# A change to a kernel

A Trainium2 kernel in Tile for eight cores. Each change is traced through the code before it is run; then its result is given, and at the end why.

## The inputs

From the reference program:

~~~python
kernel_name = 'mk_seq_postln_d1_jaxref_r4_5794e5'
~~~

The reference program's inputs, by name, type and shape, before any split over the cores:

~~~text
L0_attn_x: bfloat16 [16, 512, 256]
L0_attn_w_in: bfloat16 [768, 256]
L0_attn_w_out: bfloat16 [256, 256]
L0_ffn_wf: bfloat16 [256, 256]
L0_ffn_uf: bfloat16 [256, 256]
L0_ffn_bf: bfloat16 [256]
L0_ffn_wi: bfloat16 [256, 256]
L0_ffn_ui: bfloat16 [256, 256]
L0_ffn_bi: bfloat16 [256]
L0_ffn_wc: bfloat16 [256, 256]
L0_ffn_uc: bfloat16 [256, 256]
L0_ffn_bc: bfloat16 [256]
L0_ffn_wo: bfloat16 [256, 256]
L0_ffn_uo: bfloat16 [256, 256]
L0_ffn_bo: bfloat16 [256]
L0_ffn_in_c: bfloat16 [256]
~~~

## The kernel

This version passes the check below.

~~~python
from concourse import mybir, bass
from concourse.libnrt import PhysicalAddress, get_dma_mask_from_physical, logical_to_physical_core_id
from concourse.kernels.custom_comms.operand import DstId, remote_transfer
AF = mybir.ActivationFunctionType
ALU = mybir.AluOpType
ET = mybir.EngineType
BF = mybir.dt.bfloat16
F32 = mybir.dt.float32
NB = 16
NP = 8
H = 16
POS = 64
N_WARM = 4
CHUNKS = [(i, i + 1) for i in range(NP)]
EARLY = 2
NV = 18
HALOS = NP + 1
def input_shard_spec():
    return {"L0_attn_x": (None, ("core_a", "core_b", "hbm"), None)}
def phys_of(logical, node):
    return logical_to_physical_core_id(logical, node, trn_type="TRN2")
def halo_sends(rank, base, node):
    me = phys_of(base + rank, node)
    legal = {o: get_dma_mask_from_physical(me, phys_of(base + (rank + o) % 8, node)) for o in (1, 2)}
    free, got = 0xFFFF, {}
    for o in sorted(legal, key=lambda o: bin(legal[o]).count("1")):
        mine = [e for e in range(16) if (legal[o] & free) >> e & 1][:4]
        for e in mine:
            free &= ~(1 << e)
        got[o] = (1 << mine[0] | 1 << mine[1], 1 << mine[2] | 1 << mine[3])
    return got
HALO_INCS = 8
def kernel(tc, ins, outs):
    nc = tc.nc
    V, S, G, T, Y = nc.vector, nc.scalar, nc.gpsimd, nc.tensor, nc.sync
    out = outs[0]
    x = ins["L0_attn_x"]
    with tc.sbuf_pool(name="const", bufs=1) as cp, tc.sbuf_pool(name="wts", bufs=1) as wp, \
            tc.sbuf_pool(name="big", bufs=1) as bp, tc.sbuf_pool(name="work", bufs=2) as kp:
        warm = cp.tile([128, 512], BF, name="warm")
        V.memset(warm[:], 0.0)
        x_c = bp.tile([128, NP, 256], BF, name="x_c")
        xp = x.rearrange("(n two) s e -> two s n e", two=2)
        def load_x(q, p0, p1):
            q.dma_start(out=x_c[:, p0:p1, :], in_=xp[:, :, p0:p1, :])
        w_in_n = wp.tile([128, 6, 256], BF, name="w_in_n")
        w_out_n = wp.tile([128, 2, 256], BF, name="w_out_n")
        w_in = ins["L0_attn_w_in"].rearrange("(c p) e -> p c e", p=128)
        Y.dma_start(out=w_in_n[:, 2:4], in_=w_in[:, 2:4])
        load_x(Y, 0, 2)
        for c in (4, 0):
            Y.dma_start(out=w_in_n[:, c:c + 2], in_=w_in[:, c:c + 2])
        wn = {nm: wp.tile([128, 2, 256], BF, name="n_" + nm) for nm in ("wf", "wi", "wc", "uf", "ui", "uc", "wo", "uo")}
        def load_w(q, nm):
            q.dma_start(out=wn[nm][:], in_=ins["L0_ffn_" + nm].rearrange("(c p) e -> p c e", p=128))
        load_x(Y, 2, 8)
        Y.dma_start(out=w_out_n[:], in_=ins["L0_attn_w_out"].rearrange("(c p) e -> p c e", p=128))
        for nm in ("wf", "wi", "wc", "uf", "ui", "uc"):
            load_w(Y, nm)
        bias_n = cp.tile([128, 128], BF, name="bias_n")
        V.memset(bias_n[:], 0.0)
        for i, k in enumerate(("bf", "bi", "bc")):
            Y.dma_start(out=bias_n[2 * i:2 * i + 2, :], in_=ins["L0_ffn_" + k].rearrange("(c p) -> c p", p=128))
        bo_n = cp.tile([128, 256], BF, name="bo_n")
        V.memset(bo_n[:], 0.0)
        Y.dma_start(out=bo_n[0:1], in_=ins["L0_ffn_bo"].rearrange("(o c) -> o c", o=1))
        c0_n = cp.tile([2, 128], BF, name="c0_n")
        Y.dma_start(out=c0_n[:], in_=ins["L0_ffn_in_c"].rearrange("(c p) -> c p", p=128))
        for nm in ("wo", "uo"):
            load_w(Y, nm)
        ident = cp.tile([128, 128], BF, name="ident")
        G.memset(ident[:], 0.0)
        G.affine_select(out=ident[:], in_=ident[:], compare_op=ALU.not_equal, fill=1.0, base=0,
                        pattern=[[-1, 128]], channel_multiplier=1)
        wrap = cp.tile([128, 8, 2], F32, name="wrap")
        V.memset(wrap[:], 1.0)
        V.memset(wrap[:, 7, :], 0.0)
        V.memset(wrap[:, 6, 1:2], 0.0)
        zf = cp.tile([128, 1, 2], F32, name="zf")
        dve_pid = nc.vector.partition_id()
        V.tensor_copy(zf[:], wrap[:, bass.ds(dve_pid, 1), :])
        jb = cp.tile([128, 1], F32, name="jb")
        for b in range(2):
            G.iota(jb[64 * b:64 * b + 64], pattern=[[0, 1]], base=0, channel_multiplier=1,
                   allow_small_or_imprecise_dtypes=True)
        slope = cp.tile([128, H], F32, name="slope")
        for h in range(H):
            G.memset(slope[:, h:h + 1], -(2.0 ** (-(h + 1) * 8.0 / H)))
        w_b = cp.tile([128, H], F32, name="w_b")
        G.tensor_scalar(w_b[:], slope[:], jb[:], None, ALU.mult)
        S.activation(w_b[:], w_b[:], AF.Exp)
        kA = bp.tile([128, NP, 2, 128], BF, name="kA")
        kB = bp.tile([128, NP, 2, 128], BF, name="kB")
        vA = bp.tile([128, NP, H, NV], BF, name="vA")
        vB = bp.tile([128, NP, H, NV], BF, name="vB")
        mask = cp.tile([128, 2, 64], BF, name="mask")
        G.memset(mask[:], 1.0)
        for b in range(2):
            r = slice(64 * b, 64 * b + 64)
            G.affine_select(out=mask[r, 0], in_=mask[r, 0], compare_op=ALU.is_ge, fill=0.0, base=0,
                            pattern=[[-1, 64]], channel_multiplier=1)
            G.affine_select(out=mask[r, 1], in_=mask[r, 1], compare_op=ALU.is_ge, fill=0.0, base=0,
                            pattern=[[1, 64]], channel_multiplier=-1)
        facA = cp.tile([128, H], F32, name="facA")
        facC = cp.tile([128, H], F32, name="facC")
        S.activation(facA[:], slope[:], AF.Exp, scale=-64.0)
        S.activation(facC[:], slope[:], AF.Exp, scale=64.0)
        w_c = cp.tile([128, H], F32, name="w_c")
        V.tensor_tensor(w_c[:], w_b[:], facC[:], ALU.mult)
        V.tensor_scalar(w_b[:], w_b[:], zf[:, 0, 0:1], None, ALU.mult)
        V.tensor_scalar(facA[:], facA[:], zf[:, 0, 1:2], None, ALU.mult)
        w_a = cp.tile([128, H], F32, name="w_a")
        V.tensor_tensor(w_a[:], w_b[:], facA[:], ALU.mult)
        v0 = bp.tile([128, NP, H, NV], BF, name="v0")
        v1 = bp.tile([128, NP, H, NV], BF, name="v1")
        vC = bp.tile([128, NP, H, NV], BF, name="vC")
        for t, w, i in ((v0, w_b, 0), (v1, w_a, 1), (vC, w_c, None)):
            if i is None:
                V.memset(t[:, :, :, 17], 1.0)
            else:
                V.tensor_copy(t[:, :, :, 17], zf[:, 0, i:i + 1].unsqueeze(2).broadcast_to([128, NP, H]))
            V.tensor_copy(t[:, :, :, 16], w[:].unsqueeze(1).broadcast_to([128, NP, H]))
        sel = cp.tile([128, 6, POS], BF, name="sel")
        row0 = cp.tile([128, 128], BF, name="row0")
        V.memset(row0[:], 0.0)
        V.memset(row0[0:1], 1.0)
        parity = cp.tile([128, 2], F32, name="parity")
        V.tensor_reduce(parity[:], ident[:].rearrange("p (g r d) -> p r g d", r=2, d=16), mybir.AxisListType.XY, ALU.add)
        nhalf = cp.tile([128, 8], F32, name="nhalf")
        V.memset(nhalf[:], -0.5)
        x1 = bp.tile([128, NP, 256], BF, name="x1")
        x1T = bp.tile([128, NP, 2, 128], BF, name="x1T")
        qT = bp.tile([128, NP, 4, 2, POS], BF, name="qT")
        kC = bp.tile([128, NP, 2, 128], BF, name="kC")
        rden = bp.tile([128, NP, 2, 8, 2], F32, name="rden")
        cst = [bp.tile([128, 2, POS], BF, name=f"cst{i}") for i in range(2)]
        pps = tc.psum_pool(name="ps", bufs=1)
        pp = pps.__enter__()
        small = ["m", 4]
        def mbank(dt, shape, name):
            return pp.tile(shape, dt, name=name, tag=small[0], bufs=small[1])
        def keep_warm(n):
            wu = mbank(F32, [128, 512], "warm")
            for _ in range(n):
                T.matmul(wu[:], warm[:, 0:128], warm[:], start=True, stop=True)
        wq = wp.tile([128, 2, 256], BF, name="wq")
        wk = wp.tile([128, 2, 256], BF, name="wk")
        wv = wp.tile([128, 2, 256], BF, name="wv")
        wo_t = wp.tile([128, 2, 256], BF, name="wo_t")
        def transposed(nat, c0):
            ps = mbank(BF, [128, 2, 256], "wps")
            for kc in range(2):
                for c in range(2):
                    T.transpose(ps[:, kc, c * 128:c * 128 + 128], nat[:, c0 + c, kc * 128:kc * 128 + 128], ident[:])
            return ps
        def prep_in(c, t, engine):
            ps = transposed(w_in_n, c)
            if c == 0:
                S.activation(t[:].rearrange("p c e -> p (c e)"), ps[:].rearrange("p c e -> p (c e)"), AF.Copy, scale=0.25)
            elif engine is V:
                V.tensor_copy(t[:], ps[:])
            else:
                S.copy(t[:].rearrange("p c e -> p (c e)"), ps[:].rearrange("p c e -> p (c e)"))
        wt = {}
        def prep(nm, scale, engine=V):
            ps = transposed(wn[nm], 0)
            t = wp.tile([128, 2, 256], BF, name="t_" + nm)
            if engine is V:
                V.tensor_scalar(t[:], ps[:], scale, None, ALU.mult)
            else:
                S.activation(t[:].rearrange("p c e -> p (c e)"), ps[:].rearrange("p c e -> p (c e)"), AF.Copy, scale=scale)
            wt[nm] = t
        SC = {"wf": 0.5, "wi": 0.5, "wc": 1.0, "uf": 0.25, "ui": 0.25, "uc": 0.5, "wo": 1.0, "uo": 0.5}
        live = {}
        def x_transposes(p, xs=None):
            xs = x_c[:, p, :] if xs is None else xs
            xps = mbank(BF, [128, 2, 128], "xps")
            for kc in range(2):
                T.transpose(xps[:, kc, :], xs[:, kc * 128:kc * 128 + 128], ident[:])
            xT = kp.tile([128, 2, 128], BF, name="xT")
            V.tensor_copy(xT[:], xps[:])
            live["xT", p] = xT
        def project_k(p):
            xT = live["xT", p]
            kps = mbank(F32, [128, 2, 128], "kps")
            for m in range(2):
                for kc in range(2):
                    T.matmul(kps[:, m, :], wk[:, kc, m * 128:m * 128 + 128], xT[:, kc, :], start=kc == 0, stop=kc == 1)
            S.copy(kC[:, p].rearrange("p m n -> p (m n)"), kps[:].rearrange("p m n -> p (m n)"))
        def project_v(p):
            xT = live["xT", p]
            vps = mbank(F32, [128, 256], "vps")
            for kc in range(2):
                T.matmul(vps[:], xT[:, kc, :], wv[:, kc, :], start=kc == 0, stop=kc == 1)
            if p == 0:
                vh = vps[:].rearrange("p (h d) -> p h d", d=16)
                for t, w in ((v0, w_b), (v1, w_a), (vC, w_c)):
                    V.tensor_tensor(t[:, p, :, 0:16], vh, w[:].unsqueeze(2).broadcast_to([128, H, 16]), ALU.mult)
                send(0, ((0, "k"), (NP, "v")))
                return
            vn = kp.tile([128, H, 16], BF, name="vn")
            S.copy(vn[:].rearrange("p h d -> p (h d)"), vps[:])
            for t, w in ((v0, w_b), (v1, w_a)):
                last = G.tensor_tensor(t[:, p, :, 0:16], vn[:], w[:].unsqueeze(2).broadcast_to([128, H, 16]), ALU.mult)
            with tc.issue_after(last.ins):
                send(p, ((p, "kv"),))
            G.tensor_tensor(vC[:, p, :, 0:16], vn[:], w_c[:].unsqueeze(2).broadcast_to([128, H, 16]), ALU.mult)
        def project_q(p):
            xT = live["xT", p]
            qps = mbank(F32, [128, 2, 128], "qps")
            for m in range(2):
                for kc in range(2):
                    T.matmul(qps[:, m, :], wq[:, kc, m * 128:m * 128 + 128], xT[:, kc, :], start=kc == 0, stop=kc == 1)
            qv = qT[:, p].rearrange("p (m r) b q -> p r m (b q)", r=2)
            S.activation(qv[:, 0], qps[:], AF.Copy, scale=parity[:, 0:1])
            live["q", p] = qv, qps
        def store_q(p):
            qv, qps = live.pop(("q", p))
            V.tensor_scalar(qv[:, 1], qps[:], parity[:, 1:2], None, ALU.mult)
        AC, B_ = (0, 1), (2,)
        ks = (kA, kC, kB)
        vs = (vA, vC, vB)
        def scores(p, g0, blocks):
            if g0 == 0 and blocks == AC:
                live["pT", p] = kp.tile([128, 4, 3, 2, 128], BF, name="pT")
            pT = live["pT", p]
            t = pp.tile([128, 2, 512], F32, name="sps", tag="so", bufs=2)
            tv = t[:, :, 0:256 * len(blocks)].rearrange("p i (j m n) -> p i j m n", m=2, n=128)
            for j, blk in enumerate(blocks):
                for m in range(2):
                    for b in range(2):
                        for i in range(2):
                            r = slice(32 * (g0 + i), 32 * (g0 + i) + 32)
                            T.matmul(tv[64 * b:64 * b + 64, i, j, m, :], ks[blk][r, p, m, b * 64:b * 64 + 64],
                                     qT[r, p, 2 * m:2 * m + 2, b, :], start=True, stop=True,
                                     skip_group_check=True, tile_position=(32 * (g0 + i), 64 * b))
            S.activation(pT[:, g0:g0 + 2, blocks[0]:blocks[-1] + 1].rearrange("p i j m n -> p i (j m n)"),
                         t[:, :, 0:256 * len(blocks)], AF.Exp)
        def hide(p, groups):
            pT = live["pT", p]
            if True:
                for g in groups:
                    pv = pT[:, g, 0:2].rearrange("p j m (r q) -> p j (m r) q", r=2)
                    (G if g == 3 and p < NP - 1 else V).tensor_tensor(pv, pv, mask[:].unsqueeze(2).broadcast_to([128, 2, 4, POS]), ALU.mult)
        def values(p):
            pT = live.pop(("pT", p))
            ops = pp.tile([128, 2, 512], F32, name="ops", tag="so", bufs=2)
            ov = ops[:, :, 0:8 * NV].rearrange("p b (hp c) -> p b hp c", c=NV)
            for hp in (0, 1, 4, 5, 2, 3, 6, 7):
                m, g = hp // 4, hp % 4
                for blk in range(3):
                    for b in range(2):
                        for par in range(2):
                            T.matmul(ov[64 * par:64 * par + 64, b, hp, :],
                                     pT[64 * b:64 * b + 64, g, blk, m, 64 * par:64 * par + 64],
                                     vs[blk][64 * b:64 * b + 64, p, 2 * hp + par, :],
                                     start=hp == 0 and blk == 0, stop=blk == 2,
                                     tile_position=(64 * b, 64 * par), skip_group_check=True)
            live["ops", p] = ov
        def normalize(p):
            ov = live.pop(("ops", p))
            o_n = kp.tile([128, 2, 8, 16], BF, name="o_n")
            V.reciprocal(rden[:, p], ov[:, :, :, 16:18])
            V.tensor_tensor(o_n[:], ov[:, :, :, 0:16], rden[:, p, :, :, 0:1].broadcast_to([128, 2, 8, 16]), ALU.mult)
            live["o_n", p] = o_n
        def o_transposes(p, engine=V):
            o_n = live.pop(("o_n", p))
            ops2 = mbank(BF, [128, 2, 128], "oTps")
            for b in range(2):
                T.transpose(ops2[:, b, :], o_n[:, b].rearrange("p h d -> p (h d)"), ident[:])
            oT = kp.tile([128, 2, 2, POS], BF, name="oT")
            if engine is V:
                V.tensor_copy(oT[:].rearrange("p r b q -> p b r q"), ops2[:].rearrange("p b (r q) -> p b r q", r=2))
            else:
                S.copy(oT[:].rearrange("p r b q -> p b r q"), ops2[:].rearrange("p b (r q) -> p b r q", r=2))
            live["oT", p] = oT
        def out_project(p, xs=None):
            oT = live.pop(("oT", p))
            yps = mbank(F32, [128, 256], "yps")
            T.matmul(yps[:], ident[:], x_c[:, p, :] if xs is None else xs, start=True, stop=False)
            for par in range(2):
                T.matmul(yps[:], oT[:, par].rearrange("p b q -> p (b q)"), wo_t[:, par, :], start=False, stop=par == 1)
            live["yps", p] = yps
        def norm_stats(p):
            yps = live["yps", p]
            st6 = kp.tile([128, 6], F32, name="st6")
            V.bn_stats(st6[:], yps[:])
            mv = kp.tile([128, 2], F32, name="mv")
            V.bn_aggr(mv[:], st6[:])
            live["mv", p] = mv
            rs = kp.tile([128, 1], F32, name="rs")
            G.tensor_scalar(rs[:], mv[:, 1:2], 1e-5, None, ALU.add)
            G.tensor_tensor(rs[:], rs[:], nhalf[:, 0:1], ALU.pow)
            live["rs", p] = rs
        def norm_apply(p, dst=None):
            yps, mv, rs = (live.pop((k, p)) for k in ("yps", "mv", "rs"))
            V.tensor_scalar(x1[:, p, :] if dst is None else dst, yps[:], mv[:, 0:1], rs[:], ALU.subtract, ALU.mult)
        def x1_transposes(p, src=None, dst=None, engine=V):
            src, dst = (x1[:, p, :], x1T[:, p]) if src is None else (src, dst)
            x1ps = mbank(BF, [128, 2, 128], "x1ps")
            for kc in range(2):
                T.transpose(x1ps[:, kc, :], src[:, kc * 128:kc * 128 + 128], ident[:])
            if engine is V:
                V.tensor_copy(dst, x1ps[:])
            else:
                S.copy(dst.rearrange("p k c -> p (k c)"), x1ps[:].rearrange("p k c -> p (k c)"))
        cd = kp.tile([128, 2, 2, POS], BF, name="cd")
        def scan_x(t, xt=None, fill=0):
            p, b = t // 2, t % 2
            xt = x1T[:, p] if xt is None else xt
            bank = mbank(F32, [128, 8, POS], "zp")
            zp = bank[:, 0:6]
            for _ in range(fill):
                T.matmul(bank[:, 6:8].rearrange("p c q -> p (c q)"), warm[:, 0:128], warm[:, 0:128], start=True, stop=True, skip_group_check=True)
            T.matmul(zp.rearrange("p c q -> p (c q)"), bias_n[:], sel[:].rearrange("p c q -> p (c q)"), start=True, stop=False,
                     skip_group_check=True)
            for c in range(6):
                nm = ("f", "i", "c")[c // 2]
                m = c % 2
                for kc in range(2):
                    T.matmul(zp[:, c, :], wt["w" + nm][:, kc, m * 128:m * 128 + 128], xt[:, kc, b * 64:b * 64 + 64],
                             start=False, stop=False, skip_group_check=True)
            live["zp", t] = zp
        def scan_u(t):
            zp = live.pop(("zp", t))
            src, dst = cst[t % 2], cst[(t + 1) % 2]
            for c in range(6):
                nm = ("f", "i", "c")[c // 2]
                m = c % 2
                for kc in range(2):
                    T.matmul(zp[:, c, :], wt["u" + nm][:, kc, m * 128:m * 128 + 128], src[:, kc, :],
                             start=False, stop=kc == 1, skip_group_check=True)
            th = kp.tile([128, 6, POS], BF, name="th")
            S.activation(th[:].rearrange("p c q -> p (c q)"), zp.rearrange("p c q -> p (c q)"), AF.Tanh)
            live["th", t] = th
        def scan_c(t):
            th = live.pop(("th", t))
            src, dst = cst[t % 2], cst[(t + 1) % 2]
            a = kp.tile([128, 2, POS], F32, name="a")
            V.scalar_tensor_tensor(a[:], th[:, 0:2], 1.0, src[:], ALU.add, ALU.mult)
            g = kp.tile([128, 2, POS], F32, name="g")
            V.scalar_tensor_tensor(g[:], th[:, 2:4], 1.0, th[:, 4:6], ALU.add, ALU.mult)
            V.scalar_tensor_tensor(dst[:], a[:], 0.5, g[:], ALU.mult, ALU.add)
        half = {nm: wp.tile([128, 2, 256], BF, name="h_" + nm) for nm in ("uf", "ui", "uc", "uo")}
        def halve(nm):
            V.tensor_scalar(half[nm][:], wt[nm][:], 0.5, None, ALU.mult)
        def last_bias(t):
            z = pp.tile([128, 2, 512], F32, name="z2", tag="so", bufs=2)
            zs = {0: mbank(F32, [128, 128], "z1")[:], 1: z[:, 0, 0:256]}
            T.matmul(zs[1], bias_n[:], sel[:, 2:6].rearrange("p c q -> p (c q)"), start=True, stop=False, skip_group_check=True)
            T.matmul(zs[0], bias_n[:], sel[:, 0:2].rearrange("p c q -> p (c q)"), start=True, stop=False, skip_group_check=True)
            live["z2", t] = z, zs
        def last_x(t):
            p, b = t // 2, t % 2
            for c in range(2, 8):
                step_mm(t, c % 6, "w", wt, x1T[:, p, :, b * 64:b * 64 + 64], False)
        def step_mm(t, c, kind, table, src, stop):
            zs = live["z2", t][1]
            dst = zs[0][:, c * POS:c * POS + POS] if c < 2 else zs[1][:, (c - 2) * POS:(c - 1) * POS]
            m = c % 2
            for kc in range(2):
                T.matmul(dst, table[kind + ("f", "i", "c")[c // 2]][:, kc, m * 128:m * 128 + 128], src[:, kc],
                         start=False, stop=stop and kc == 1, skip_group_check=True)
        def last_u(t, operands):
            for table, src in operands[:-1]:
                for c in range(2, 8):
                    step_mm(t, c % 6, "u", table, src, False)
            table, src = operands[-1]
            z, zs = live["z2", t]
            thi = kp.tile([128, 4, POS], BF, name="thi")
            thf = kp.tile([128, 2, POS], BF, name="thf")
            for c in range(2, 6):
                step_mm(t, c, "u", table, src, True)
            S.activation(thi[:].rearrange("p c q -> p (c q)"), zs[1], AF.Tanh)
            for c in range(2):
                step_mm(t, c, "u", table, src, True)
            S.activation(thf[:].rearrange("p c q -> p (c q)"), zs[0], AF.Tanh)
            live.pop(("z2", t))
            live["th2", t] = thi, thf
        endA = kp.tile([128, 2, POS], BF, name="endA", bufs=1)
        endG = kp.tile([128, 2, POS], BF, name="endG", bufs=1)
        def last_c(t):
            thi, thf = live.pop(("th2", t))
            src, dst = cst[t % 2], cst[(t + 1) % 2]
            a, g = (endA, endG) if t == NB - 1 else (kp.tile([128, 2, POS], BF, name=nm) for nm in ("a2", "g2"))
            V.scalar_tensor_tensor(g[:], thi[:, 0:2], 1.0, thi[:, 2:4], ALU.add, ALU.mult)
            V.scalar_tensor_tensor(a[:], thf[:], 1.0, src[:], ALU.add, ALU.mult)
            if t == NB - 1:
                for kc in range(2):
                    V.scalar_tensor_tensor(cd[:, kc], a[:, kc].unsqueeze(1).broadcast_to([128, 2, POS]), 0.5,
                                           g[:, kc].unsqueeze(1).broadcast_to([128, 2, POS]), ALU.mult, ALU.add)
            else:
                V.scalar_tensor_tensor(dst[:], a[:], 0.5, g[:], ALU.mult, ALU.add)
            live["ag", t] = [(wt, g), (half, a)]
        chip = [list(range(8))]
        land = [bp.tile([128, 8, p1 - p0, 256], BF, name=f"land{c}") for c, (p0, p1) in enumerate(CHUNKS)]
        cc_cm = tc.collective(replica_groups=chip, shared_outs=[kA[:], kB[:], vA[:], vB[:]] + [t[:] for t in land], sems=HALOS + len(CHUNKS) + 2)
        cc = cc_cm.__enter__()
        def send(p, parts):
            for arm in tc.SwitchCoreId([ET.Pool]):
                rank = arm.logical % 8
                base, node = arm.logical - rank, arm.node_id_4
                for slot, what in parts:
                    moves = []
                    for o, (mk, mv_) in halo_sends(rank, base, node).items():
                        pa = PhysicalAddress.from_phys(phys_of(base + (rank + o) % 8, node), node_id=node)
                        to = [DstId(rid=pa.rid, pnc=pa.pnc)]
                        kd, vd, vsrc = (kB, vB, v0) if o == 1 else (kA, vA, v1)
                        if len(what) == 1:
                            mk = mv_ = mk | mv_
                        if "k" in what:
                            moves.append(remote_transfer(dst_ids=to, dma_engine_mask=mk, remote_sem=cc.sems[slot].sem,
                                                         src=kC[:, p].rearrange("p m c -> p (m c)"),
                                                         dst=kd[:, p].rearrange("p m c -> p (m c)")))
                        if "v" in what:
                            moves.append(remote_transfer(dst_ids=to, dma_engine_mask=mv_, remote_sem=cc.sems[slot].sem,
                                                         src=vsrc[:, p].rearrange("p h c -> p (h c)"),
                                                         dst=vd[:, p].rearrange("p h c -> p (h c)")))
                    cc.remote_dma_fused(moves, local_sem=cc.sems[-2])
            for slot, what in parts:
                cc.wait_inc(cc.sems[slot], HALO_INCS, acquire=([kA[:, p], kB[:, p]] if "k" in what else []) +
                            ([vA[:, p], vB[:, p]] if "v" in what else []), expected_ns=3000)
        hh = {}
        def head(k, i):
            return hh[k][:, i * 256:i * 256 + 256]
        def h_begin(k):
            if k not in hh:
                hh[k] = pp.tile([128, 512], F32, name="hh", tag="m", bufs=4)
            T.matmul(hh[k][:], row0[:], bo_n[:].unsqueeze(1).broadcast_to([128, 2, 256]), start=True, stop=False, skip_group_check=True)
            for i in range(2):
                for kc in range(2):
                    T.matmul(head(k, i), x1T[:, 2 * k + i, kc, :], wt["wo"][:, kc, :], start=False, stop=False, skip_group_check=True)
        w_out_p = wp.tile([128, 2, 2, 8, 16], BF, name="w_out_p")
        def part_out():
            for c in range(2):
                G.tensor_copy(w_out_p[:, c], w_out_n[:, c].rearrange("p (hp two d) -> p two hp d", two=2, d=16))
        def prep_out():
            ps = mbank(BF, [128, 2, 256], "wps")
            for par in range(2):
                for c in range(2):
                    T.transpose(ps[:, par, c * 128:c * 128 + 128], w_out_p[:, c, par].rearrange('p h d -> p (h d)'), ident[:])
            V.tensor_copy(wo_t[:], ps[:])
        def prep_sel():
            G.tensor_scalar(sel[:, 0:4, :], ident[:, 0:4].unsqueeze(2).broadcast_to([128, 4, POS]), 0.5, None, ALU.mult)
            G.tensor_copy(sel[:, 4:6, :], ident[:, 4:6].unsqueeze(2).broadcast_to([128, 2, POS]))
        def prep_state():
            c0ps = mbank(BF, [128, 2], "c0ps")
            T.transpose(c0ps[:], c0_n[:], ident[0:2, 0:2])
            V.tensor_scalar(cst[0][:], c0ps[:].unsqueeze(2).broadcast_to([128, 2, POS]), 2.0, None, ALU.mult)
        limits = cp.tile([128, 8], F32, name="limits")
        G.memset(limits[:], 1e13)
        G.memset(limits[:, 0:2], 1e22)
        lim = cp.tile([128, 1], F32, name="lim")
        onesf = cp.tile([128, 128], BF, name="onesf")
        G.memset(onesf[:], 1.0)
        def flags():
            rv = rden[:].rearrange("p n b h c -> p (n b h) c")
            ok = kp.tile([128, 128, 2], BF, name="ok", bufs=1)
            V.tensor_scalar(ok[:, :, 0], rv[:, :, 0], lim[:], None, ALU.is_le)
            V.tensor_scalar(ok[:, :, 1], rv[:, :, 1], 1e-8, None, ALU.is_ge)
            return ok
        def tally(ok):
            cps = mbank(F32, [128, 256], "cps")
            T.matmul(cps[:], onesf[:], ok[:].rearrange("p n c -> p (n c)"), start=True, stop=True)
            return cps
        def count_unsafe(cps):
            tot = kp.tile([128, 1], F32, name="tot", bufs=1)
            V.tensor_reduce(tot[:], cps[:], mybir.AxisListType.X, ALU.add)
            cnt = kp.tile([128, 1], mybir.dt.int32, name="cnt", bufs=1)
            V.tensor_scalar(cnt[:], tot[:], -1.0, float(128 * 256), ALU.mult, ALU.add)
            return cnt
        def redo():
            with tc.sbuf_pool(name="redo", bufs=2) as rp, tc.sbuf_pool(name="redo1", bufs=1) as r1:
                small[:] = "so", 2
                dist = r1.tile([128, 192], F32, name="dist")
                for par in range(2):
                    G.iota(dist[64 * par:64 * par + 64], pattern=[[-1, 192]], base=128, channel_multiplier=1,
                           allow_small_or_imprecise_dtypes=True)
                bias = r1.tile([128, 8, 192], F32, name="bias")
                for hp in range(8):
                    for par in range(2):
                        r = slice(64 * par, 64 * par + 64)
                        G.tensor_scalar(bias[r, hp], dist[r], 2.0 ** (-(2 * hp + par + 1) * 8.0 / H), None, ALU.mult)
                        G.affine_select(out=bias[r, hp], in_=bias[r, hp], compare_op=ALU.is_ge, fill=-1e30, base=128,
                                        pattern=[[-1, 192]], channel_multiplier=1)
                        G.affine_select(out=bias[r, hp], in_=bias[r, hp], compare_op=ALU.is_ge, fill=-1e30, base=0,
                                        pattern=[[1, 192]], channel_multiplier=-1)
                edges = r1.tile([128, 8, 2], F32, name="edges")
                G.memset(edges[:], 0.0)
                G.memset(edges[:, 0, :], -1e30)
                G.memset(edges[:, 1, 0:1], -1e30)
                edge = r1.tile([128, 1, 2], F32, name="edge")
                V.tensor_copy(edge[:], edges[:, bass.ds(dve_pid, 1), :])
                for blk in range(2):
                    bv = bias[:, :, 64 * blk:64 * blk + 64]
                    V.tensor_scalar(bv, bv, edge[:, 0, blk:blk + 1], None, ALU.add)
                unB = r1.tile([128, H], F32, name="unB")
                V.tensor_scalar(unB[:], slope[:], jb[:], None, ALU.mult)
                S.activation(unB[:], unB[:], AF.Exp, scale=-1.0)
                unA = r1.tile([128, H], F32, name="unA")
                V.tensor_tensor(unA[:], unB[:], facC[:], ALU.mult)
                xsteps = r1.tile([128, NP, 2, 2, POS], BF, name="xsteps")
                prep_state()
                with tc.For_i(0, NP, 1) as p:
                    at = bass.ds(p, 1)
                    xs = rp.tile([128, 256], BF, name="xs")
                    V.tensor_copy(xs[:].unsqueeze(1), x_c[:, at, :])
                    qs = rp.tile([128, 4, 2, POS], BF, name="qs")
                    V.tensor_copy(qs[:].rearrange("p c b q -> p (c b q)").unsqueeze(1), qT[:, at].rearrange("p n c b q -> p n (c b q)"))
                    kk = rp.tile([128, 2, 2, 3, 64], BF, name="kk")
                    for blk, k in enumerate((kA, kB, kC)):
                        V.tensor_copy(kk[:, :, :, blk, :].rearrange("p m b c -> p (m b) c"),
                                      k[:, at].rearrange("p n m (b c) -> p (n m b) c", b=2))
                    plain = []
                    for v, un in ((vA, unA), (vB, unB)):
                        t = rp.tile([128, H, NV], BF, name="came")
                        V.tensor_copy(t[:].rearrange("p h c -> p (h c)").unsqueeze(1), v[:, at].rearrange("p n h c -> p n (h c)"))
                        u = rp.tile([128, H, 16], BF, name="plain")
                        V.tensor_tensor(u[:], t[:, :, 0:16], un[:].unsqueeze(2).broadcast_to([128, H, 16]), ALU.mult)
                        plain.append(u)
                    x_transposes("r", xs)
                    xT = live.pop(("xT", "r"))
                    vps = mbank(F32, [128, 256], "vps")
                    for kc in range(2):
                        T.matmul(vps[:], xT[:, kc, :], wv[:, kc, :], start=kc == 0, stop=kc == 1)
                    own = rp.tile([128, H, 16], BF, name="own")
                    V.tensor_copy(own[:].rearrange("p h d -> p (h d)"), vps[:])
                    values_of = (plain[0], plain[1], own)
                    o_n = kp.tile([128, 2, 8, 16], BF, name="o_n")
                    with tc.For_i(0, 2, 1) as m:
                        am = bass.ds(m, 1)
                        bm = rp.tile([128, 4, 192], F32, name="bm")
                        V.tensor_copy(bm[:].rearrange("p g k -> p (g k)").unsqueeze(1), bias[:].rearrange("p (m g) k -> p m (g k)", m=2)[:, am])
                        qm = rp.tile([128, 2, 2, POS], BF, name="qm")
                        V.tensor_copy(qm[:].rearrange("p r b q -> p (r b q)").unsqueeze(1), qs[:].rearrange("p (m r) b q -> p m (r b q)", r=2)[:, am])
                        km = rp.tile([128, 2, 3, 64], BF, name="km")
                        V.tensor_copy(km[:].rearrange("p b k c -> p (b k c)").unsqueeze(1), kk[:].rearrange("p m b k c -> p m (b k c)")[:, am])
                        values_of = []
                        for v in (plain[0], plain[1], own):
                            vm = rp.tile([128, 8, 16], BF, name=f"vm{len(values_of)}")
                            V.tensor_copy(vm[:].rearrange("p h d -> p (h d)").unsqueeze(1), v[:].rearrange("p (m h) d -> p m (h d)", m=2)[:, am])
                            values_of.append(vm)
                        om = rp.tile([128, 2, 4, 16], BF, name="om")
                        for b in range(2):
                            rb = slice(64 * b, 64 * b + 64)
                            for g in range(4):
                                rg = slice(32 * g, 32 * g + 32)
                                sps = mbank(F32, [128, 192], "rsps")
                                for par in range(2):
                                    T.matmul(sps[64 * par:64 * par + 64, :], qm[rg, par, b, :],
                                             km[rg, b].rearrange("p k c -> p (k c)"), start=True, stop=True, skip_group_check=True,
                                             tile_position=(32 * g, 64 * par))
                                sb = rp.tile([128, 192], F32, name="sb")
                                V.tensor_tensor(sb[:], sps[:], bm[:, g], ALU.add)
                                top = rp.tile([128, 1], F32, name="top")
                                V.tensor_reduce(top[:], sb[:], mybir.AxisListType.X, ALU.max, negate=True)
                                pr = rp.tile([128, 192], BF, name="pr")
                                den = rp.tile([128, 1], F32, name="den")
                                S.activation(pr[:], sb[:], AF.Exp, bias=top[:], accum_out=den[:])
                                V.reciprocal(den[:], den[:])
                                tps = mbank(F32, [128, 3, 128], "rtps")
                                for blk in range(3):
                                    T.matmul(tps[rb, blk, :], pr[:, 64 * blk:64 * blk + 64], ident[:], start=True, stop=True,
                                             skip_group_check=True, tile_position=(0, 64 * b))
                                pt = rp.tile([128, 3, 128], BF, name="pt")
                                S.copy(pt[rb].rearrange("p k c -> p (k c)"), tps[rb].rearrange("p k c -> p (k c)"))
                                ops = mbank(F32, [128, 2, 16], "rops")
                                for blk in range(3):
                                    T.matmul(ops[:].rearrange("p h d -> p (h d)"), pt[rb, blk, :],
                                             values_of[blk][rb, 2 * g:2 * g + 2, :].rearrange("p h d -> p (h d)"),
                                             start=blk == 0, stop=blk == 2, skip_group_check=True, tile_position=(64 * b, 0))
                                for par in range(2):
                                    rq = slice(64 * par, 64 * par + 64)
                                    V.tensor_scalar(om[rq, b, g, :], ops[rq, par, :], den[rq], None, ALU.mult)
                        for b in range(2):
                            V.tensor_copy(o_n[:, b].rearrange("p (m g) d -> p m (g d)", m=2)[:, am], om[:, b].rearrange("p g d -> p (g d)").unsqueeze(1))
                    live["o_n", "r"] = o_n
                    o_transposes("r")
                    out_project("r", xs[:])
                    norm_stats("r")
                    row = rp.tile([128, 256], BF, name="row")
                    norm_apply("r", row[:])
                    V.tensor_copy(x1[:, at, :], row[:].unsqueeze(1))
                    col = rp.tile([128, 2, 128], BF, name="col")
                    x1_transposes("r", row, col[:])
                    V.tensor_copy(x1T[:, at].rearrange("p n k c -> p n (k c)"), col[:].rearrange("p k c -> p (k c)").unsqueeze(1))
                    for b in range(2):
                        V.tensor_copy(xsteps[:, at, b], col[:, :, 64 * b:64 * b + 64].unsqueeze(1))
                with tc.For_i(0, NB, 1) as t:
                    col = rp.tile([128, 2, POS], BF, name="xcol")
                    V.tensor_copy(col[:].rearrange("p k q -> p (k q)").unsqueeze(1),
                                  xsteps[:].rearrange("p n b k q -> p (n b) (k q)")[:, bass.ds(t, 1), :])
                    scan_x(0, col)
                    scan_u(0)
                    scan_c(0)
                    V.tensor_copy(cst[0][:], cst[1][:])
                G.memset(endA[:], 0.0)
                G.tensor_copy(endG[:], cst[0][:])
                G.tensor_copy(cd[:], cst[0][:].unsqueeze(2).broadcast_to([128, 2, 2, POS]))
                h_begin(0)
                small[:] = "m", 4
        order = tc.manual_schedule(engines={ET.PE, ET.DVE, ET.Pool})
        order.__enter__()
        keep_warm(N_WARM)
        prep_in(2, wk, V)
        x_transposes(0)
        prep_in(4, wv, S)
        prep_in(0, wq, S)
        project_k(0)
        part_out()
        project_v(0)
        x_transposes(1)
        project_q(0)
        store_q(0)
        keep_warm(1)
        project_k(1)
        project_v(1)
        x_transposes(2)
        project_q(1)
        prep_out()
        scores(0, 0, AC)
        store_q(1)
        prep("wf", SC["wf"])
        prep("wi", SC["wi"])
        project_k(2)
        project_v(2)
        scores(0, 0, B_)
        hide(0, (0, 1))
        project_q(2)
        scores(0, 2, AC)
        x_transposes(3)
        scores(0, 2, B_)
        store_q(2)
        prep("wc", SC["wc"])
        project_k(3)
        hide(0, (2, 3))
        project_v(3)
        project_q(3)
        store_q(3)
        prep("uf", SC["uf"])
        for p in range(1, NP - 1):
            scores(p, 0, AC)
            if p >= 1:
                values(p - 1)
            if p == 1:
                keep_warm(2)
            if p >= 2:
                x1_transposes(p - 2)
            if p >= 1:
                normalize(p - 1)
            scores(p, 0, B_)
            if p >= 2:
                scan_x(2 * p - 4, fill=2 if p == 5 else 0)
            hide(p, (0, 1))
            if p >= 2:
                scan_u(2 * p - 4)
                scan_c(2 * p - 4)
            else:
                prep("ui", SC["ui"])
            scores(p, 2, AC)
            if p >= 1:
                o_transposes(p - 1)
            if p == 1:
                prep("uc", SC["uc"])
                prep_sel()
                prep_state()
            if p + 3 < NP:
                x_transposes(p + 3)
            scores(p, 2, B_)
            if p >= 2:
                scan_x(2 * p - 3)
            hide(p, (3,))
            out_project(p - 1)
            norm_stats(p - 1)
            hide(p, (2,))
            if p + 3 < NP:
                project_k(p + 3)
            else:
                keep_warm(2)
            if p >= 2:
                scan_u(2 * p - 3)
            if p >= 2 and p < NP - 1:
                scan_c(2 * p - 3)
            if p >= 1 and p < NP - 1:
                norm_apply(p - 1)
            if p >= 3:
                halve(("uf", "ui", "uc", "uo")[p - 3])
            if p + 3 < NP:
                project_v(p + 3)
                project_q(p + 3)
                store_q(p + 3)
            else:
                keep_warm(2)
            if p in (2, 3):
                nm = ("wo", "uo")[p - 2]
                prep(nm, SC[nm])
        p = NP - 1
        scores(p, 0, AC)
        values(p - 1)
        x1_transposes(p - 2)
        normalize(p - 1)
        scores(p, 0, B_)
        scan_x(10)
        hide(p, (0, 1))
        scan_u(10)
        scores(p, 2, AC)
        o_transposes(p - 1)
        scan_c(10)
        scores(p, 2, B_)
        out_project(p - 1)
        scan_x(11)
        hide(p, (2, 3))
        norm_stats(p - 1)
        scan_u(11)
        values(p)
        keep_warm(2)
        scan_c(11)
        normalize(p)
        norm_apply(p - 1)
        o_transposes(p, engine=S)
        x1_transposes(p - 1, engine=S)
        keep_warm(1)
        out_project(p)
        last_bias(12)
        last_x(12)
        V.tensor_copy(lim[:], limits[:, bass.ds(dve_pid, 1)])
        ok = flags()
        last_u(12, [(wt, cst[0])])
        norm_stats(p)
        last_c(12)
        cps = tally(ok)
        last_bias(13)
        last_x(13)
        last_u(13, live["ag", 12])
        norm_apply(p)
        last_bias(14)
        x1_transposes(p, engine=S)
        last_x(14)
        last_c(13)
        unsafe = count_unsafe(cps)
        last_u(14, [(wt, cst[0])])
        last_bias(15)
        last_x(15)
        last_c(14)
        unsafe = nc.values_load(unsafe[0:1, 0:1], min_val=0, max_val=128 * 256)
        last_u(15, live["ag", 14])
        h_begin(0)
        last_c(15)
        order.__exit__(None, None, None)
        with tc.If(unsafe > 0):
            redo()
        order = tc.manual_schedule(engines={ET.PE, ET.DVE, ET.Pool})
        order.__enter__()
        ov = out.rearrange("(k tt) (r p) e -> tt p r k e", tt=2, r=8)
        mine = [t[:, 0] for t in land]
        def gather(c):
            for arm in tc.SwitchCoreId([ET.Pool, ET.SP]):
                rank = arm.logical % 8
                dst = phys_of(arm.logical - rank, arm.node_id_4)
                pa = PhysicalAddress.from_phys(dst, node_id=arm.node_id_4)
                if c == len(CHUNKS):
                    cc.wait_inc(cc.sems[-2], HALOS * HALO_INCS, acquire_for_writing=[kC[:], v0[:], v1[:]], block_collective=True)
                if rank != 0:
                    if c < len(CHUNKS):
                        mask_ = get_dma_mask_from_physical(arm.pa.phys % 128, dst % 128)
                        cc.remote_dma(land[c][:, rank], mine[c], remote_sem=cc.sems[HALOS + c], pid=pa.pnc,
                                      routing_id=pa.rid, dma_engine_mask=mask_, local_sem=cc.sems[-1])
                        if c == len(CHUNKS) - 1:
                            cc.wait_inc(cc.sems[-1], len(CHUNKS) * bin(mask_).count("1"), acquire_for_writing=mine,
                                        block_collective=True)
                    continue
                if c < EARLY:
                    p0, p1 = CHUNKS[c]
                    for tt in range(2):
                        Y.dma_start(out=ov[tt][:, 0, p0:p1, :], in_=mine[c][64 * tt:64 * tt + 64])
                if c > 0:
                    p0, p1 = CHUNKS[c - 1]
                    cc.wait_inc(cc.sems[HALOS + c - 1], 3 * 16 + 4 * 8, acquire=[land[c - 1][:, 1:8]])
                    r0 = 1 if c - 1 < EARLY else 0
                    for tt in range(2):
                        for i in range(p1 - p0):
                            Y.dma_start(out=ov[tt][:, r0:8, p0 + i, :], in_=land[c - 1][64 * tt:64 * tt + 64, r0:8, i, :])
        hbs, mvs, rss, pows = {}, {}, {}, {}
        def finish_chunk(c):
            for i in range(CHUNKS[c][1] - CHUNKS[c][0]):
                V.tensor_scalar(mine[c][:, i], hbs[c][:, i], mvs[c][:, i, 0:1], rss[c][:, i:i + 1], ALU.subtract, ALU.mult)
        for c, (p0, p1) in enumerate(CHUNKS):
            n = p1 - p0
            k, i0 = p0 // 2, p0 % 2
            if k not in hh:
                h_begin(k)
            dst = hh[k][:, 256 * i0:256 * (i0 + n)]
            ends = [(wt, endG), (half, endA)] if c == 0 else [(wt, cd)]
            for table, st in ends:
                for kc in range(2):
                    stop = kc == 1 and table is ends[-1][0]
                    if c > 0:
                        T.matmul(dst, st[:, kc].rearrange("p b q -> p (b q)"), table["uo"][:, kc, :], start=False, stop=stop, skip_group_check=True)
                        continue
                    for b in range(2):
                        T.matmul(dst[64 * b:64 * b + 64], st[:, kc], table["uo"][:, kc, :], start=False, stop=stop,
                                 tile_position=(0, 64 * b), skip_group_check=True)
            hb = hbs[c] = kp.tile([128, n, 256], BF, name=f"hb{c}", bufs=1)
            S.activation(hb[:].rearrange("p i e -> p (i e)"), dst, AF.Tanh)
            if c in (1, 3, 5):
                h_begin((c + 1) // 2)
            V.tensor_tensor(hb[:], hb[:], x1[:, p0:p1, :], ALU.add)
            mv2 = mvs[c] = kp.tile([128, n, 2], F32, name=f"mv2{c}", bufs=1)
            st6 = kp.tile([128, n, 6], F32, name=f"st6{c}", bufs=1)
            for i in range(n):
                V.bn_stats(st6[:, i], hb[:, i])
            if c > 0:
                finish_chunk(c - 1)
                with tc.issue_after(pows[c - 1].ins):
                    gather(c - 1)
            for i in range(n):
                V.bn_aggr(mv2[:, i], st6[:, i])
            rs2 = rss[c] = kp.tile([128, n], F32, name=f"rs2{c}", bufs=1)
            V.tensor_scalar(rs2[:], mv2[:, :, 1], 1e-5, None, ALU.add)
            pows[c] = G.tensor_tensor(rs2[:], rs2[:], nhalf[:, 0:n], ALU.pow)
        finish_chunk(len(CHUNKS) - 1)
        gather(len(CHUNKS) - 1)
        gather(len(CHUNKS))
        order.__exit__(None, None, None)
        cc_cm.__exit__(None, None, None)
        pps.__exit__(None, None, None)
~~~

## The check

Each version is built for the chip and then run in the instruction-level simulator with its race detector on. The run must end, and the outputs must be finite and agree with the reference within bounds. A version can fail by a data race, a semaphore race, a deadlock, NaN or inf, wrong values, a read of memory that it has not written, or a refusal by the build. The simulator fills memory that was never written with NaN and refuses most reads of bytes that still belong to an earlier tile. Tile gives a tile its slot at its first write; tiles of one tag take their slots in the order in which the code first writes them, while other ready work may be reordered; a deadlock over slots is found when the kernel is built.

## Change 1, to the kernel above

~~~diff
--- before.py
+++ after.py
@@ -736,6 +736,7 @@
         last_bias(14)
         x1_transposes(p, engine=S)
         last_x(14)
+        h_begin(0)
         last_c(13)
         unsafe = count_unsafe(cps)
         last_u(14, [(wt, cst[0])])
@@ -744,7 +745,6 @@
         last_c(14)
         unsafe = nc.values_load(unsafe[0:1, 0:1], min_val=0, max_val=128 * 256)
         last_u(15, live["ag", 14])
-        h_begin(0)
         last_c(15)
         order.__exit__(None, None, None)
         with tc.If(unsafe > 0):
@@ -769,10 +769,6 @@
                             cc.wait_inc(cc.sems[-1], len(CHUNKS) * bin(mask_).count("1"), acquire_for_writing=mine,
                                         block_collective=True)
                     continue
-                if c < EARLY:
-                    p0, p1 = CHUNKS[c]
-                    for tt in range(2):
-                        Y.dma_start(out=ov[tt][:, 0, p0:p1, :], in_=mine[c][64 * tt:64 * tt + 64])
                 if c > 0:
                     p0, p1 = CHUNKS[c - 1]
                     cc.wait_inc(cc.sems[HALOS + c - 1], 3 * 16 + 4 * 8, acquire=[land[c - 1][:, 1:8]])
@@ -780,6 +776,9 @@
                     for tt in range(2):
                         for i in range(p1 - p0):
                             Y.dma_start(out=ov[tt][:, r0:8, p0 + i, :], in_=land[c - 1][64 * tt:64 * tt + 64, r0:8, i, :])
+        def own(c, queue):
+            for tt in range(2):
+                queue.dma_start(out=ov[tt][:, 0, c, :], in_=mine[c][64 * tt:64 * tt + 64, 0])
         hbs, mvs, rss, pows = {}, {}, {}, {}
         def finish_chunk(c):
             for i in range(CHUNKS[c][1] - CHUNKS[c][0]):
@@ -811,13 +810,16 @@
                 V.bn_stats(st6[:, i], hb[:, i])
             if c > 0:
                 finish_chunk(c - 1)
+                if c == 1:
+                    own(0, Y)
+                if c == 4:
+                    own(1, S)
                 with tc.issue_after(pows[c - 1].ins):
                     gather(c - 1)
             for i in range(n):
                 V.bn_aggr(mv2[:, i], st6[:, i])
             rs2 = rss[c] = kp.tile([128, n], F32, name=f"rs2{c}", bufs=1)
-            V.tensor_scalar(rs2[:], mv2[:, :, 1], 1e-5, None, ALU.add)
-            pows[c] = G.tensor_tensor(rs2[:], rs2[:], nhalf[:, 0:n], ALU.pow)
+            pows[c] = G.scalar_tensor_tensor(rs2[:], mv2[:, :, 1], 1e-5, nhalf[:, 0:n], ALU.add, ALU.pow)
         finish_chunk(len(CHUNKS) - 1)
         gather(len(CHUNKS) - 1)
         gather(len(CHUNKS))
~~~

### Trace

1. The hunks in order.
   - `h_begin(0)` moves from after `last_u(15, ...)` to after `last_x(14)`. It touches PSUM tag "m" (4 slots), `hh[0]`, `x1T[:, 0..1]`, `wt["wo"]`, `row0` and `bo_n`.
   - The `if c < EARLY` block leaves the rank-0 arm of `gather`. It held SP DMAs from `mine[0]` and `mine[1]` to `out`.
   - New `own(c, queue)`: two DMAs of [64, 256] from `mine[c]` to `ov[tt][:, 0, c, :]`.
   - `own(0, Y)` at c == 1 and `own(1, S)` at c == 4, outside the core switch.
   - `rs2`: a DVE add followed by a Pool pow becomes one Pool `scalar_tensor_tensor`.

2. Operands of the moved `h_begin(0)`. It reads `x1T[:, 0]` and `x1T[:, 1]`, written by `x1_transposes(p - 2)` at p = 2 and p = 3. `wt["wo"]` comes from `prep` at p == 2. `row0` and `bo_n` date from the setup. All are written in the code well before `last_x(14)`.

3. Slots of tag "m". First writes in code order near the move: yps(7), z1(12), cps, z1(13), z1(14), x1ps(7), hh[0], z1(15). Can hh[0] wait on something behind itself?
   - At the new place, yps(7) was last read by `norm_apply(p)`, earlier in the code. z1(13) was last read by the tanh in `last_u(13)`, also earlier. x1ps(7) was last read by the `S.copy` of `x1_transposes(p, engine=S)`.
   - cps is still open, because `count_unsafe(cps)` now comes after `h_begin(0)`; z1(14) is also open.
   - Live tiles are therefore cps, z1(14) and hh[0]: 3 of 4.
   - If slots rotate strictly (yps a, z1(12) b, cps c, z1(13) d, z1(14) a, x1ps b, hh[0] c), hh[0] on PE waits for the DVE reduce of cps. Before that reduce, DVE holds `last_c(13)`, which needs tanh 13, fed by `last_u(13)`, ahead of `h_begin` on PE. The reduce itself needs only `tally`, also ahead on PE. There is no cycle.

4. The tail of that tag. z1(15) then has z1(14), perhaps cps, and hh[0] as neighbours; one slot remains, and z1(14) closes with `last_u(14)`, which precedes `last_bias(15)` on PE. From c = 0 on, hh[0] to hh[3] come in the former order, so only the start of hh[0]'s lifetime changed.

5. Does another group clear hh[0]'s partial sums? The Trainium skill on PSUM says that `first_mm` clears bits over the whole 2 KiB bank in the quadrants written. hh[0] is [128, 512] F32, exactly 2048 bytes per partition, so it fills its own bank. z1(15) and z2(15) are separate tiles in separate slots. The closing matmuls use start=False and add to columns 0..255 (c = 0) and 256..511 (c = 1). The sum survives.

6. The redo branch. `redo` ends with `h_begin(0)`, where `k not in hh` is false, so it writes the same tile with start=True over all 512 columns and both heads. The earlier partial sum is replaced with the recomputed `x1T`. While redo runs, `small[:] = "so", 2` keeps its tiles off tag "m". The local tile named `own` in `redo` is assigned there, so it is local and does not meet the new function.

7. Shapes of `own`. `ov` has axes tt, p, r, k, e, so `ov[tt][:, 0, c, :]` is [64, 256]. `mine[c]` is `land[c][:, 0]`, [128, 1, 256]; `[64*tt:64*tt+64, 0]` gives [64, 256]. Both sides are BF or as the removed copy had them, so no new cast. `S` and `Y` both issue HWDGE DMAs.

8. Coverage of `out` on rank 0. Chunks 0 and 1 use `r0 = 1`, so row block 0 must come from `own`: called with 0 and with 1. Chunks 2 to 7 use r0 = 0. Nothing is missing or written twice.

9. Order of `own` reads. At c = 1, `finish_chunk(0)` writes `mine[0]` on DVE and `own(0, Y)` follows. `mine[1]` is written at c = 2; `own(1, S)` follows at c = 4. Both are read-after-write cases that Tile tracks. Remote writes reach `land[c][:, rank]` with rank 1..7 only, so index 0 is never a remote destination. On ranks 1..7 the remote send of `mine[1]` only reads beside the read by `own`. The last `wait_inc(..., acquire_for_writing=mine)` comes in gather(7), after both reads in code order.

10. All eight cores now run `own`, where only rank 0 did. Does this overwrite rank 0's result? If `out` were one shared DRAM tensor, ranks 1..7 would write their rows into block 0. But the gather sends the rows of ranks 1..7 into rank 0's `land` and lets rank 0 store them, which fits an `out` of each core's own. The declaration is not printed. Under that reading, the other cores fill part of an output which they never completed before either.

11. The emptied arm. For rank 0 at c = 0 the body is now empty: `rank != 0` is false and `c > 0` is false. Its sibling arms carry a send on Pool. No wait went with the removed DMAs, and no semaphore count in `gather` changed: 3 * 16 + 4 * 8 counts remote increments only. Whether a wholly empty arm is accepted is not printed.

12. Could SP or ACT block? `own(0, Y)` waits for DVE's `finish_chunk(0)`, which needs the Pool pow of c = 0 and nothing from SP. `own(1, S)` waits for DVE work of c = 2, which needs only tanh 2 and earlier. At c = 4 tanh 4 precedes it in the code. Neither queue waits on its own later work.

13. The fused Pool op. in0 `mv2[:, :, 1]` is [128, 1] F32 with a step, the scalar is 1e-5, in1 `nhalf[:, 0:1]` is [128, 1] F32, and the result is (var + 1e-5) ** -0.5. The order of operations matches `ALU.add, ALU.pow`, and in1 = -0.5 is the exponent. All operands are in SBUF, so the ban on PSUM for GpSimd is met. Pool already runs `pow` in `tensor_tensor`. Whether Pool takes `scalar_tensor_tensor` the Trainium skill does not say; every other use in this code is on DVE. This stays a residual risk of refusal.

14. Dependencies of that op. `mv2` is written by DVE's `bn_aggr`, read by Pool, and `rs2` by DVE in `finish_chunk`: cross-engine edges that Tile guards. The former in-place read of `rs2` is gone. `pows[c]` still holds the returned instruction, so `issue_after(pows[c - 1].ins)` keeps its anchor on Pool.

15. Weighing. No race, cycle, unwritten read or wrong value follows from the printed lines. The riskiest new access is the read of `mine[1]` on ACT's queue at c = 4 beside the collective; it closes because `finish_chunk(1)` precedes it and remote writes go to `land[c][:, rank]` with `rank != 0`. What remains is a possible refusal of the Pool op or the empty arm, and a shared `out`. The forecast is a pass.

Verdict before the run: it passes the check (chance of passing: 77 in 100).

### Result

The version was refused by the build.

~~~text
ValueError: I-7755: Engine Pool is invalid for TensorScalarPtr instruction. Must be DVE. A scalar_tensor_tensor runs only on the Vector engine (DVE), and the compiler refuses the program. Use nc.vector.scalar_tensor_tensor
~~~

## Trying a fix

Step 13 left this refusal open: I-7755 bars the TensorScalarPtr behind `pows[c] = G.scalar_tensor_tensor(...)` from Pool. The repair can keep add and pow on Pool in allowed forms; `norm_stats` prints that pair, `G.tensor_scalar` then `G.tensor_tensor`. No other `G.scalar_tensor_tensor` is printed.

~~~diff
--- before.py
+++ after.py
@@ -820,5 +820,6 @@
                 V.bn_aggr(mv2[:, i], st6[:, i])
             rs2 = rss[c] = kp.tile([128, n], F32, name=f"rs2{c}", bufs=1)
-            pows[c] = G.scalar_tensor_tensor(rs2[:], mv2[:, :, 1], 1e-5, nhalf[:, 0:n], ALU.add, ALU.pow)
+            G.tensor_scalar(rs2[:], mv2[:, :, 1], 1e-5, None, ALU.add)
+            pows[c] = G.tensor_tensor(rs2[:], rs2[:], nhalf[:, 0:n], ALU.pow)
         finish_chunk(len(CHUNKS) - 1)
         gather(len(CHUNKS) - 1)
~~~

Both Pool forms already build in `norm_stats`, with the same constants and an in-place pow, so the refusal should go. Each Q7 core reads back only partitions it wrote, and `pows[c]` still names the pow that `issue_after` needs. The build stopped early, so the empty rank-0 arm at c = 0, `own` running on all cores and the moved `h_begin(0)` remain untested. These are smaller risks, and a pass is likely. Chance of passing: 82 in 100.

The patched version passed the check.

The pass confirms that the refusal came from the fused Pool line alone. The patch cures the fault; it was not run on a chip. It keeps the add off DVE, the moved `h_begin(0)`, the emptied arm and `own`, which passed together and are not proven singly. It gives up the fusion: Pool now runs two instructions, with `rs2` passed between them, where before the change it ran only the pow. The add could also return to `V`, as before the change.

## Why change 1 failed

The rule that decides is one of engine and instruction: a `scalar_tensor_tensor` is built for the Vector engine only, whatever its operands, memory space or ALU operations. It comes from the build's own message. Before the change these lines were protected because the add was a `V.tensor_scalar` and the power a `G.tensor_tensor`, each a form that its engine takes; every `scalar_tensor_tensor` was issued through `V`.

On a chip. The build refuses this version, so no program exists and nothing reaches a chip.

The trace in hindsight. Step 13 named the deciding risk but weighed it too lightly; step 15's forecast of a pass was false. Step 13 tested the memory, the operand order and the exponent, then noted that "Pool already runs `pow` in `tensor_tensor`". Support for the ALU operation does not show support for the instruction that carries it. The printed code gave a strong hint, though not the rule itself: `norm_stats` computes the same (variance + 1e-5) to the power -0.5 on Pool in two instructions.

The other risks of step 15 did not come true under the check: the patched version keeps the empty arm and `own` on every core.

To carry over. When a change fuses instructions on Pool, check that the fused instruction itself is allowed on that engine; seeing its ALU operation in another Pool instruction does not show it, and `scalar_tensor_tensor` is refused there.
